# A change to a kernel

A Trainium2 kernel in Tile for eight cores. Each change is traced through the code before it is run; then its result is given, and at the end why.

## The inputs

From the reference program:

~~~python
kernel_name = 'mk_adaln_d1_jaxref_r4_58890e'
_drawn_inputs = setup_float32
def setup_float32(seed: int=0):
    np.random.seed(seed)
    _w = jnp.asarray
    def _L0_attn_setup():
        import jax, jax.numpy as jnp
        import numpy as np
        B, T, EMB, HEADS = (4, 512, 256, 16)
        CHUNK = EMB // HEADS
        key = jax.random.key(0)
        kx, kq, kk, kv, ku = jax.random.split(key, 5)
        s = CHUNK ** (-0.5)
        return {'x': jax.random.normal(kx, (B, T, EMB), jnp.float32), 'Wq': jax.random.normal(kq, (CHUNK, CHUNK), jnp.float32) * s, 'Wk': jax.random.normal(kk, (CHUNK, CHUNK), jnp.float32) * s, 'Wv': jax.random.normal(kv, (CHUNK, CHUNK), jnp.float32) * s, 'Wu': jax.random.normal(ku, (EMB, EMB), jnp.float32) * EMB ** (-0.5), 'bu': jnp.zeros((EMB,), jnp.float32)}
    _L0_attn_in = _L0_attn_setup()
    def _L0_ffn_setup():
        import jax, jax.numpy as jnp
        import numpy as np
        E = 16
        K = 4
        NG = 4
        TG = 2
        SCALE = 2.5
        NORM_TOPK = True
        H = 256
        I = 128
        SH_I = I * 2
        B, S = (2, 512)
        key = jax.random.key(0)
        ks = jax.random.split(key, 9)
        def w(k, shape, fan_in):
            return jax.random.normal(k, shape, jnp.float32) * (1.0 / np.sqrt(fan_in))
        return {'hidden_states': jax.random.normal(ks[0], (B, S, H), jnp.float32), 'gate_w': w(ks[1], (E, H), H), 'gate_bias': jnp.zeros((E,), jnp.float32), 'Wg': w(ks[2], (E, I, H), H), 'Wu': w(ks[3], (E, I, H), H), 'Wd': w(ks[4], (E, H, I), I), 'Ws_g': w(ks[5], (SH_I, H), H), 'Ws_u': w(ks[6], (SH_I, H), H), 'Ws_d': w(ks[7], (H, SH_I), SH_I)}
    _L0_ffn_in = _L0_ffn_setup()
    _L0_c = _w((lambda *s: np.random.randn(*s).astype(np.float32) * 0.05)(1, 256))
    _L0_wmod = _w((lambda *s: np.random.randn(*s).astype(np.float32) * 0.05)(256, 6 * 256) * 256 ** (-0.5))
    _d = {'L0_attn_x': _L0_attn_in['x'], 'L0_attn_Wq': _L0_attn_in['Wq'], 'L0_attn_Wk': _L0_attn_in['Wk'], 'L0_attn_Wv': _L0_attn_in['Wv'], 'L0_attn_Wu': _L0_attn_in['Wu'], 'L0_attn_bu': _L0_attn_in['bu'], 'L0_ffn_gate_w': _L0_ffn_in['gate_w'], 'L0_ffn_gate_bias': _L0_ffn_in['gate_bias'], 'L0_ffn_Wg': _L0_ffn_in['Wg'], 'L0_ffn_Wu': _L0_ffn_in['Wu'], 'L0_ffn_Wd': _L0_ffn_in['Wd'], 'L0_ffn_Ws_g': _L0_ffn_in['Ws_g'], 'L0_ffn_Ws_u': _L0_ffn_in['Ws_u'], 'L0_ffn_Ws_d': _L0_ffn_in['Ws_d'], 'L0_c': _L0_c, 'L0_wmod': _L0_wmod}
    _x0 = _d['L0_attn_x']
    _d['L0_attn_x'] = jax.random.normal(jax.random.fold_in(jax.random.key(0), 1), (1, 4096, 256), dtype=_x0.dtype)
    del _x0
    return _d
def setup_float32(seed=0):
    import zlib
    import numpy as np
    out = dict(_drawn_inputs(seed))
    spreads = {'L0_attn_bu': (0.0, 0.1), 'L0_ffn_gate_bias': (0.0, 0.1)}
    factors = {}
    for name, (base, spread) in spreads.items():
        noise = np.random.default_rng([zlib.crc32(name.encode()), seed]).standard_normal(out[name].shape)
        drawn = base * np.exp(spread * noise) if base else spread * noise
        out[name] = jnp.asarray(drawn.astype(out[name].dtype))
    for name, factor in factors.items():
        out[name] = (out[name] * factor).astype(out[name].dtype)
    return out
def setup_inputs():
    return {k: jnp.asarray(v).astype(jnp.bfloat16) for k, v in setup_float32(0).items()}
~~~

## The kernel

This version passes the check below. Parts that the changes do not touch are left out, as marked.

~~~python
import numpy as np
import ml_dtypes
from concourse import mybir, bass
from concourse.libnrt import (
    PhysicalAddress,
    get_dma_mask_from_physical,
    logical_to_physical_core_id,
)
ACT = mybir.ActivationFunctionType
ALU = mybir.AluOpType
AX = mybir.AxisListType
F32 = mybir.dt.float32
BF = mybir.dt.bfloat16
I32 = mybir.dt.int32
PE = mybir.EngineType.PE
POOL = mybir.EngineType.Pool
T, D, H, C = 4096, 256, 16, 16
NB = 32
NQ = 512
# ... lines 20 to 23 left out
def _consts():
    ident = np.eye(128, dtype=np.float32)
    bm = np.zeros((128, 8, 32), np.float32)
    for p in range(128):
        bm[p, p // 16, :16] = 1.0
    rep = np.zeros((128, 128), np.float32)
# ... lines 30 to 32 left out
    sel = np.zeros((128, 16, 128), np.float32)
# ... lines 34 to 43 left out
        m[r] = (p <= 8 * q + r).astype(np.float32)
    return m.astype(ml_dtypes.bfloat16)
def kernel(tc, ins, outs):
    nc = tc.nc
    V, S, G, P, SP = nc.vector, nc.scalar, nc.gpsimd, nc.tensor, nc.sync
    x = ins["L0_attn_x"]
    out = outs[0]
    cb_d = nc.inline_tensor(_consts(), name="cbf")
# ... lines 52 to 66 stand in the diff
        tc.psum_pool(name="psb", bufs=1) as psb,
        tc.psum_pool(name="psv", bufs=1) as psv,
    ):
        ALL = {PE, POOL, mybir.EngineType.Activation, mybir.EngineType.DVE, mybir.EngineType.SP}
        def tile_a():
            return psa.tile([128, 4, 512], F32, name="scA")
        def tile_b():
            return psb.tile([128, 3, 512], F32, name="scB")
        def tile_v():
            return psv.tile([128, 512], F32, name="pv")
        pieces = [[0, 15, 16, 17], [12, 13, 14], [18, 19, 20], [9, 10, 11], [21, 22, 23], [6, 7, 8], [24, 25, 26],
                  [3, 4, 5], [27, 28, 29], [1, 2], [30, 31]]
        batches = [[0], [1, 2], [3, 4], [5, 6], [7, 8], [9, 10]]
        where = {}
        for pi, pc in enumerate(pieces):
# ... lines 82 to 96 stand in the diff
            wqkv = cst.tile([16, 3, 16], BF, name="wqkv")
            for i, n in enumerate(["L0_attn_Wq", "L0_attn_Wk", "L0_attn_Wv"]):
                G.dma_start(out=wqkv[:, i, :], in_=ins[n][:, :])
            cw = cst.tile([128, 512 + 2048], BF, name="cw")
            S.dma_start(out=cw[:, 0:512], in_=cb_d[:, 0:512])
            ident = cw[:, 0:128]
# ... lines 103 to 127 stand in the diff
                if pi < 5:
                    if pi == 0:
                        ka = cst.tile([128, 8192], BF, name="KA")
                        ko = 0
                    KT[pi] = ka[:, ko : ko + 512 * len(pc)].rearrange("p (b g t) -> p b g t", g=4, t=128)
                    ko += 512 * len(pc)
                else:
                    KT[pi] = cst.tile([128, len(pc), 4, 128], BF, name=f"K{pi}")[:]
# ... lines 136 to 140 left out
            one11 = cst.tile([1, 128], BF, name="one11")
# ... lines 142 to 144 left out
            S.activation(out=warm[:], in_=warm[:], func=ACT.Exp)
            wkr = cst.tile([16, 2, 8, 32], BF, name="wkr")
            G.memset(wkr[:], 0.0)
            ql = cst.tile([128, 2, 8, 32], BF, name="ql")
            G.memset(ql[:], 0.0)
            wqr = cst.tile([16, 8, 16], BF, name="wqr")
            G.tensor_copy(out=wqr[:], in_=bc(wqkv[:, 0, :].unsqueeze(1), [16, 8, 16]))
            G.tensor_scalar(out=wkr[:, 0, :, 0:16], in0=bc(wqkv[:, 1, :].unsqueeze(1), [16, 8, 16]), scalar1=1.0 / 16, scalar2=None, op0=ALU.mult)
# ... lines 153 to 182 stand in the diff
            for k in range(2):
                P.matmul(pv0[:, k * 128 : (k + 1) * 128], lhsT=scb[:, k * 128 : (k + 1) * 128], rhs=one11[:], start=True, stop=True, skip_group_check=True)
            P.matmul(pv0[:, 256:512], lhsT=wqr[:].rearrange("p h c -> p (h c)"), rhs=wkr[:, 0].rearrange("p h c -> p (h c)"), start=True, stop=True, skip_group_check=True)
            cT = cst.tile([128, 2, 128], BF, name="cT")
            S.copy(out=cT[:], in_=pv0[:, 0:256].rearrange("p (k m) -> p k m", k=2))
            for j in range(4):
                for k in range(2):
# ... lines 190 to 297 stand in the diff
                for n, sn, dst in (("Wg", "Ws_g", wgT), ("Wu", "Ws_u", wuT)):
                    SP.dma_start_transpose(
                        out=dst[:, :, 0:16, :].rearrange("p k e i -> p k (e i)"),
                        in_=ins["L0_ffn_" + n].rearrange("e i h -> (e i) h"))
                    SP.dma_start_transpose(
                        out=dst[:, :, 16:18, :].rearrange("p k e i -> p k (e i)"), in_=ins["L0_ffn_" + sn][:, :])
                SP.dma_start_transpose(
                    out=wdT[:, 0:16, :].rearrange("p e d -> p (e d)").unsqueeze(1), in_=ins["L0_ffn_Wd"].rearrange("e h i -> (e h) i"))
                SP.dma_start_transpose(out=wdT[:, 16:18, :], in_=ins["L0_ffn_Ws_d"][:, :])
# ... lines 307 to 317 stand in the diff
                V.tensor_scalar(out=ab[:], in0=src, scalar1=-1.0, scalar2=None, op0=ALU.mult)
                V.tensor_tensor(out=ab[:], in0=src, in1=ab[:], op=ALU.max)
# ... lines 320 to 359 stand in the diff
                    V.tensor_copy(out=vl[:, k, 16:17], in_=uc[:, k : k + 1])
                V.memset(oh[:], 0.0)
                V.memset(oh[:, 16:17], 1.0)
            def fold_wuv(gs):
                pm = tile_b()
                for i, g in enumerate(gs):
                    P.matmul(pm[:, i, 0:256], lhsT=vl[:, g // 2, (g % 2) * 128 : (g % 2) * 128 + 128], rhs=wu_T[:, g // 2, :], start=True, stop=(g != 0))
                    if g == 0:
                        P.matmul(pm[:, i, 0:256], lhsT=oh[:], rhs=bu[:], start=False, stop=True)
                for i, g in enumerate(gs):
                    V.tensor_tensor(out=wuv[:, g, :], in0=pm[:, i, 0:256], in1=gaB[:], op=ALU.mult)
            def gb_diag():
# ... lines 372 to 374 left out
            def fold_wd(j):
                V.tensor_tensor(
                    out=wdT[:, 2 * j : 2 * j + 2, :], in0=wdT[:, 2 * j : 2 * j + 2, :],
                    in1=bc(gbB[:].unsqueeze(1), [128, 2, D]), op=ALU.mult)
# ... lines 379 to 388 left out
            chunks = [(g, kind, ch) for g in range(4) for kind, ch in gch]
            nch = len(gch)
# ... lines 391 to 429 left out
            def emit_pv(ci, pt, acc):
                g, kind, ch = chunks[ci]
                last = ci % nch == nch - 1
                for u in range(2):
                    for j, (s, hh) in enumerate(ch):
# ... lines 435 to 438 left out
                        nb_ = NQ - 16 * b
                        pi, jj = where[b]
                        P.matmul(
                            acc[32 * hh : 32 * hh + 32, 16 * b : NQ],
                            lhsT=VP[pi][:, jj, 4 * g + hh, :],
                            rhs=pt[:, j, off : off + nb_],
                            start=(b == 0), stop=last, tile_position=(0, 32 * hh), skip_group_check=True,
# ... lines 446 to 476 stand in the diff
                    scs[ci + 2] = emit_qk(ci + 2)
                emit_pv(ci, pt, acc)
                if ci % nch == nch - 1:
                    finish_group(acc)
            S.activation(out=warm[:], in_=warm[:], func=ACT.Silu)
            x1 = cst.tile([128, 4, D], F32, name="x1")
# ... lines 483 to 506 stand in the diff
            lg = tr_tile(F32)
            for t in range(4):
                for k in range(2):
                    P.matmul(lg[:, t * 16 : t * 16 + 16], lhsT=hT[:, k, t * 128 : (t + 1) * 128], rhs=gwT[:, k, :], start=(k == 0), stop=(k == 1), skip_group_check=True)
            sg = wk.tile([128, 4, 16], F32, name="sg")
            S.activation(out=sg[:], in_=lg[:, 0:64].rearrange("p (t e) -> p t e", t=4), func=ACT.Tanh, scale=0.5)
            V.tensor_scalar(out=sg[:], in0=sg[:], scalar1=0.5, scalar2=0.5, op0=ALU.mult, op1=ALU.add)
            sf = wk.tile([128, 4, 16], F32, name="sf")
# ... lines 515 to 556 left out
            V.tensor_reduce(out=sm[:], in_=cwt[:], axis=AX.X, op=ALU.add)
            V.tensor_scalar(out=sm[:], in0=sm[:], scalar1=1e-20, scalar2=None, op0=ALU.add)
            V.reciprocal(out=sm[:], in_=sm[:])
            cwb = wk.tile([128, 4, 16], BF, name="cwb")
            V.scalar_tensor_tensor(out=cwb[:], in0=cwt[:], scalar=2.5, in1=bc(sm[:], [128, 4, 16]), op0=ALU.mult, op1=ALU.mult)
            cwT_ps = tr_tile()
            for t in range(4):
# ... lines 564 to 619 stand in the diff
~~~

## The check

Each version is built for the chip and then run in the instruction-level simulator with its race detector on. The run must end, and the outputs must be finite and agree with the reference within bounds. A version can fail by a data race, a semaphore race, a deadlock, NaN or inf, wrong values, a read of memory that it has not written, or a refusal by the build. The simulator fills memory that was never written with NaN and refuses most reads of bytes that still belong to an earlier tile. Tile gives a tile its slot at its first write; tiles of one tag take their slots in the order in which the code first writes them, while other ready work may be reordered; a deadlock over slots is found when the kernel is built.

## Change 1, to the kernel above

~~~diff
--- before.py
+++ after.py
@@ -52,15 +52,13 @@
     mk_d = nc.inline_tensor(_masks(), name="cmask")
     def bc(ap, shape):
         return ap.to_broadcast(shape)
-    pid = SP.partition_id()
     with (
         tc.sbuf_pool(name="cst", bufs=1) as cst,
         tc.sbuf_pool(name="wk", bufs=2) as wk,
-        tc.sbuf_pool(name="wst", bufs=7) as wst,
+        tc.sbuf_pool(name="wst", bufs=24) as wst,
         tc.sbuf_pool(name="ppa", bufs=3) as ppa,
         tc.sbuf_pool(name="ppb", bufs=2) as ppb,
         tc.sbuf_pool(name="w1", bufs=1) as w1,
-        tc.sbuf_pool(name="xpool", bufs=5) as xpool,
         tc.sbuf_pool(name="qpool", bufs=8) as qpool,
         tc.sbuf_pool(name="hpool", bufs=1) as hpool,
         tc.psum_pool(name="psa", bufs=1) as psa,
@@ -82,15 +80,21 @@
             for j, b in enumerate(pc):
                 where[b] = (pi, j)
         with tc.manual_schedule(engines=ALL):
+            xp = {}
+            xall = cst.tile([128, 32, D], BF, name="XR")
+            def load_piece(pi):
+                pc = pieces[pi]
+                if pi == 0:
+                    SP.dma_start(out=xall[:, 0, :], in_=x[0, 0:128, :])
+                    pc = pc[1:]
+                SP.dma_start(
+                    out=xall[:, pc[0] : pc[-1] + 1, :],
+                    in_=x[0, pc[0] * 128 : (pc[-1] + 1) * 128, :].rearrange("(b p) d -> p b d", p=128),
+                )
+                xp[pi] = [xall[:, b, :] for b in pieces[pi]]
+            load_piece(0)
             crow = cst.tile([1, 256], BF, name="crow")
             S.dma_start(out=crow[:], in_=ins["L0_c"][:, :])
-            xq = cst.tile([128, 4, D], BF, name="xq")
-            SP.dma_start(
-                out=xq[:],
-                in_=x.rearrange("o (t p r) d -> (o r) p t d", r=8, p=128)[bass.ds(pid, 1)].rearrange(
-                    "o p t d -> (o p) t d"
-                ),
-            )
             wmod = cst.tile([128, 2, 1536], BF, name="wmod")
             wm = ins["L0_wmod"].rearrange("(k p) n -> p k n", p=128)
             S.dma_start(out=wmod[:, :, 0:512], in_=wm[:, :, 0:512])
@@ -103,25 +107,21 @@
             bm = cw[:, 128:384]
             rep = cw[:, 384:512]
             sel = cw[:, 512:2560].rearrange("p (e m) -> p e m", e=16)
-            xp = {}
-            def load_piece(pi):
-                pc = pieces[pi]
-                if pi == 0:
-                    t = cst.tile([128, 4, D], BF, name="xp0")
-                    SP.dma_start(out=t[:, 0, :], in_=x[0, 0:128, :])
-                    SP.dma_start(out=t[:, 1:4, :], in_=x[0, 15 * 128 : 18 * 128, :].rearrange("(b p) d -> p b d", p=128))
-                else:
-                    t = xpool.tile([128, 3, D], BF, name="xp")
-                    SP.dma_start(
-                        out=t[:, 0 : len(pc), :],
-                        in_=x[0, pc[0] * 128 : (pc[-1] + 1) * 128, :].rearrange("(b p) d -> p b d", p=128),
-                    )
-                xp[pi] = t
-            load_piece(0)
+            pid = SP.partition_id()
+            xq = cst.tile([128, 4, D], BF, name="xq")
+            SP.dma_start(
+                out=xq[:],
+                in_=x.rearrange("o (t p r) d -> (o r) p t d", r=8, p=128)[bass.ds(pid, 1)].rearrange(
+                    "o p t d -> (o p) t d"
+                ),
+            )
             load_piece(1)
             load_piece(2)
+            SP.dma_start(out=wmod[:, :, 512:1536], in_=wm[:, :, 512:1536])
             mask = cst.tile([128, 16], BF, name="mask")
             SP.dma_start(out=mask[:], in_=mk_d[bass.ds(pid, 1)].rearrange("o p m -> (o p) m"))
+            for pi in range(3, 11):
+                load_piece(pi)
             VP, KT = {}, {}
             for pi, pc in enumerate(pieces):
                 VP[pi] = cst.tile([128, len(pc), 16, 32], BF, name=f"V{pi}")
@@ -153,30 +153,55 @@
             G.tensor_copy(out=wkr[:, 1, :, 0:16], in_=bc(wqkv[:, 2, :].unsqueeze(1), [16, 8, 16]))
             for pi in (1, 2):
                 fill_v(G, pi)
-            def rstd_of(st, n, eng):
-                s, d, v, y, t, r, nb = (wst.tile([128, 8], F32, name="ln")[:, 0:n] for _ in range(7))
-                eng.tensor_tensor(out=d, in0=st[:, :, 1], in1=st[:, :, 4], op=ALU.subtract)
-                eng.tensor_tensor(out=v, in0=st[:, :, 2], in1=st[:, :, 5], op=ALU.add)
-                eng.tensor_tensor(out=s, in0=st[:, :, 1], in1=st[:, :, 4], op=ALU.add)
-                eng.tensor_scalar(out=v, in0=v, scalar1=1.0 / 256, scalar2=1e-5, op0=ALU.mult, op1=ALU.add)
-                eng.scalar_tensor_tensor(out=d, in0=d, scalar=0.25, in1=d, op0=ALU.mult, op1=ALU.mult)
-                eng.tensor_tensor(out=v, in0=v, in1=d, op=ALU.add)
-                eng.tensor_scalar(
-                    out=y.bitcast(I32), in0=v.bitcast(I32), scalar1=-0.5, scalar2=1597463007.0, op0=ALU.mult, op1=ALU.add
-                )
-                for it in range(2):
-                    dst = r if it == 1 else y
-                    eng.scalar_tensor_tensor(out=t, in0=y, scalar=-0.5, in1=y, op0=ALU.mult, op1=ALU.mult)
-                    eng.tensor_tensor(out=t, in0=t, in1=v, op=ALU.mult)
-                    eng.scalar_tensor_tensor(out=dst, in0=t, scalar=1.5, in1=y, op0=ALU.add, op1=ALU.mult)
-                eng.scalar_tensor_tensor(out=nb, in0=s, scalar=-0.5, in1=r, op0=ALU.mult, op1=ALU.mult)
-                return r, nb
+            gbias = cst.tile([1, 16], BF, name="gbias")
+            G.dma_start(out=gbias[:], in_=ins["L0_ffn_gate_bias"][None, :])
+            def ln_chain(st, n, want_nb=False):
+                def nt():
+                    return wst.tile([128, 8], F32, name="ln")[:, 0:n]
+                R = {}
+                d, v, sm_, w, y, yk, t = (nt() for _ in range(7))
+                R["mean"], R["r"] = nt(), nt()
+                fs = [
+                    lambda: V.tensor_tensor(out=d, in0=st[:, :, 1], in1=st[:, :, 4], op=ALU.subtract),
+                    lambda: V.tensor_tensor(out=v, in0=st[:, :, 2], in1=st[:, :, 5], op=ALU.add),
+                    lambda: V.scalar_tensor_tensor(out=d, in0=d, scalar=64.0, in1=d, op0=ALU.mult, op1=ALU.mult),
+                    lambda: V.tensor_tensor(out=sm_, in0=st[:, :, 1], in1=st[:, :, 4], op=ALU.add),
+                    lambda: V.scalar_tensor_tensor(out=w, in0=d, scalar=256 * 1e-5, in1=v, op0=ALU.add, op1=ALU.add),
+                    lambda: V.tensor_scalar(out=R["mean"], in0=sm_, scalar1=0.5, scalar2=None, op0=ALU.mult),
+                    lambda: V.tensor_scalar(
+                        out=y.bitcast(I32), in0=w.bitcast(I32), scalar1=-0.5, scalar2=1597463007.0, op0=ALU.mult, op1=ALU.add),
+                    lambda: V.tensor_tensor(out=t, in0=y, in1=y, op=ALU.mult),
+                    lambda: V.tensor_scalar(out=yk, in0=y, scalar1=-5.0, scalar2=None, op0=ALU.mult),
+                    lambda: V.tensor_tensor(out=w, in0=t, in1=w, op=ALU.mult),
+                    lambda: V.scalar_tensor_tensor(out=t, in0=w, scalar=-4.2, in1=w, op0=ALU.add, op1=ALU.mult),
+                    lambda: V.scalar_tensor_tensor(out=t, in0=t, scalar=7.0, in1=w, op0=ALU.add, op1=ALU.mult),
+                    lambda: V.scalar_tensor_tensor(out=R["r"], in0=t, scalar=-7.0, in1=yk, op0=ALU.add, op1=ALU.mult),
+                ]
+                if want_nb:
+                    R["nb"] = nt()
+                    fs.append(lambda: V.scalar_tensor_tensor(
+                        out=R["nb"], in0=sm_, scalar=-0.5, in1=R["r"], op0=ALU.mult, op1=ALU.mult))
+                return fs, R
+            def weave(main, fill, at):
+                for i, f in enumerate(main):
+                    f()
+                    if i in at and fill:
+                        fill.pop(0)()
+                while fill:
+                    fill.pop(0)()
             th = w1.tile([1, 256], F32, name="th")
             S.activation(out=th[:], in_=crow[:], func=ACT.Tanh, scale=0.5)
             sc_c = w1.tile([1, 256], F32, name="sc_c")
             scb = w1.tile([1, 256], BF, name="scb")
+            st = wk.tile([128, 8, 6], F32, name="st_k")
+            V.bn_stats(out=st[:, 4, :], in_=xp[0][0])
             V.scalar_tensor_tensor(out=sc_c[:], in0=th[:], scalar=1.0, in1=crow[:], op0=ALU.add, op1=ALU.mult)
+            V.bn_stats(out=st[:, 5, :], in_=xp[0][1])
             V.tensor_scalar(out=scb[:], in0=sc_c[:], scalar1=0.5, scalar2=None, op0=ALU.mult)
+            for j in range(2, 4):
+                V.bn_stats(out=st[:, 4 + j, :], in_=xp[0][j])
+            for t in range(4):
+                V.bn_stats(out=st[:, t, :], in_=xq[:, t, :])
             pa = tile_a()
             pb = tile_b()
             pv0 = tile_v()
@@ -190,108 +215,125 @@
                     P.matmul(pb[:, 0, j : j + 1], lhsT=wmod[:, k, 128 * j : 128 * j + 128], rhs=cT[:, k, 0:1], start=(k == 0), stop=(k == 1))
             for k in range(2):
                 P.matmul(pb[:, 1, 0:512], lhsT=cT[:, k, :], rhs=wmod[:, k, 0:512], start=(k == 0), stop=(k == 1))
-            st = wk.tile([128, 8, 6], F32, name="st_k")
-            for t in range(4):
-                V.bn_stats(out=st[:, t, :], in_=xq[:, t, :])
             bmA = cst.tile([128, 8, 16], BF, name="bmA")
-            V.tensor_tensor(
-                out=bmA[:], in0=pv0[:, 256:512].rearrange("p (h c) -> p h c", h=8)[:, :, 0:16],
-                in1=bm.rearrange("p (h c) -> p h c", h=8)[:, :, 0:16], op=ALU.mult)
-            for j in range(4):
-                V.bn_stats(out=st[:, 4 + j, :], in_=xp[0][:, j, :])
-            rq, nq_ = rstd_of(st, 8, V)
             mcol = cst.tile([128, 8], F32, name="mcol")
-            V.tensor_copy(out=mcol[:, 0:2], in_=pb[:, 0, 0:2])
-            V.tensor_scalar(out=mcol[:, 2:4], in0=pb[:, 0, 2:4], scalar1=1.0, scalar2=None, op0=ALU.add)
+            ch_, R0 = ln_chain(st, 8, want_nb=True)
+            weave(ch_, [
+                lambda: V.tensor_tensor(
+                    out=bmA[:], in0=pv0[:, 256:512].rearrange("p (h c) -> p h c", h=8)[:, :, 0:16],
+                    in1=bm.rearrange("p (h c) -> p h c", h=8)[:, :, 0:16], op=ALU.mult),
+                lambda: V.tensor_copy(out=mcol[:, 0:2], in_=pb[:, 0, 0:2]),
+                lambda: V.tensor_scalar(out=mcol[:, 2:4], in0=pb[:, 0, 2:4], scalar1=1.0, scalar2=None, op0=ALU.add),
+            ], (6, 9, 10))
+            rq, mq, nq_ = R0["r"], R0["mean"], R0["nb"]
             zq = w1.tile([128, 4, D], BF, name="zq")
-            def v_write(eng, pi, j, r, nb):
+            def v_write(eng, pi, j, r, mean, nb=None):
                 o = VP[pi][:, j, :, 0:16]
-                i_ = xp[pi][:, j, :].rearrange("p (h c) -> p h c", h=16)
+                i_ = xp[pi][j].rearrange("p (h c) -> p h c", h=16)
                 if eng is S:
                     S.activation(out=o, in_=i_, func=ACT.Identity, scale=r, bias=nb)
                 else:
-                    eng.tensor_scalar(out=o, in0=i_, scalar1=r, scalar2=nb, op0=ALU.mult, op1=ALU.add)
+                    eng.tensor_scalar(out=o, in0=i_, scalar1=mean, scalar2=r, op0=ALU.subtract, op1=ALU.mult)
             def k_dma(pi):
-                n = len(pieces[pi])
                 SP.dma_start_transpose(
                     out=KT[pi].rearrange("p b g t -> p (b g) t"), in_=VP[pi][:].rearrange("p b h c -> p (b h c)"))
-            for t in range(4):
-                V.tensor_scalar(out=zq[:, t, :], in0=xq[:, t, :], scalar1=rq[:, t : t + 1], scalar2=nq_[:, t : t + 1], op0=ALU.mult, op1=ALU.add)
-                v_write(S, 0, t, rq[:, 4 + t : 5 + t], nq_[:, 4 + t : 5 + t])
+            for t, eng in ((0, S), (1, G), (2, S), (3, G)):
+                v_write(eng, 0, t, rq[:, 4 + t : 5 + t], mq[:, 4 + t : 5 + t], nq_[:, 4 + t : 5 + t])
             k_dma(0)
+            zt = pa[:, 0:2, :].rearrange("p a b -> p (a b)").bitcast(BF)
+            zqT = hpool.tile([128, 2, NQ], BF, name="hT")
+            def zq_half(k):
+                for t in range(4):
+                    c = slice(k * 128, (k + 1) * 128)
+                    V.tensor_scalar(out=zq[:, t, c], in0=xq[:, t, c], scalar1=mq[:, t : t + 1], scalar2=rq[:, t : t + 1], op0=ALU.subtract, op1=ALU.mult)
+                    P.transpose(zt[:, k * 1024 + t * 128 : k * 1024 + (t + 1) * 128], zq[:, t, c], ident)
+            zq_half(0)
             V.scalar_tensor_tensor(
                 out=ql[:, :, :, 0:16],
                 in0=pb[:, 1, 256:512].rearrange("p (k h c) -> p k h c", k=2, h=8), scalar=1.0,
                 in1=bc(bmA[:].unsqueeze(1), [128, 2, 8, 16]), op0=ALU.add, op1=ALU.mult)
-            zt = pa[:, 0:2, :].rearrange("p a b -> p (a b)").bitcast(BF)
-            zqT = hpool.tile([128, 2, NQ], BF, name="hT")
+            V.tensor_scalar(out=zqT[:, 0, :], in0=zt[:, 0:512], scalar1=mcol[:, 2:3], scalar2=mcol[:, 0:1], op0=ALU.mult, op1=ALU.add)
+            Q = [qpool.tile([128, NQ], BF, name="Q") for _ in range(4)]
+            def q_mm(g, dst):
+                P.matmul(dst, lhsT=ql[:, g // 2].rearrange("p h c -> p (h c)")[:, (g % 2) * 128 : (g % 2) * 128 + 128], rhs=zqT[:, g // 2, :], start=True, stop=True)
+            q_mm(0, pa[:, 2, :])
+            V.tensor_copy(out=Q[0][:], in_=pa[:, 2, :])
+            zq_half(1)
+            S.activation(out=zqT[:, 1, :], in_=zt[:, 1024:1536], func=ACT.Identity, scale=mcol[:, 3:4], bias=mcol[:, 1:2])
+            modr = cst.tile([128, 1536], F32, name="modr")
+            rvr = cst.tile([128, 256], F32, name="rvr")
+            gbiasB = cst.tile([128, 16], F32, name="gbiasB")
+            S.copy(out=modr[:, 0:512], in_=pb[:, 1, :])
             for k in range(2):
-                for t in range(4):
-                    P.transpose(zt[:, k * 1024 + t * 128 : k * 1024 + (t + 1) * 128], zq[:, t, k * 128 : (k + 1) * 128], ident)
-            V.tensor_scalar(out=zqT[:, 0, :], in0=zt[:, 0:512], scalar1=mcol[:, 2:3], scalar2=mcol[:, 0:1], op0=ALU.mult, op1=ALU.add)
-            S.activation(out=zqT[:, 1, :], in_=zt[:, 1024:1536], func=ACT.Identity, scale=mcol[:, 3:4], bias=mcol[:, 1:2])
-            Q = []
-            for g in range(4):
-                dst = (pa[:, 2, :], pa[:, 3, :], pb[:, 2, :], pv0[:])[g]
-                P.matmul(dst, lhsT=ql[:, g // 2].rearrange("p h c -> p (h c)")[:, (g % 2) * 128 : (g % 2) * 128 + 128], rhs=zqT[:, g // 2, :], start=True, stop=True)
-                qt = qpool.tile([128, NQ], BF, name="Q")
-                if g % 2 == 0:
-                    V.tensor_copy(out=qt[:], in_=dst)
-                else:
-                    S.copy(out=qt[:], in_=dst)
-                Q.append(qt)
-            def prep_batch(bi):
-                fs = []
-                st_ = {}
-                def stats():
-                    st_["s"] = wk.tile([128, 8, 6], F32, name="st_k")
-                col = 0
-                cols = []
-                for pi in batches[bi]:
-                    for j in range(len(pieces[pi])):
-                        cols.append((pi, j, col))
-                        col += 1
-                n = col
-                for i, (pi, j, c) in enumerate(cols):
-                    def f(i=i, pi=pi, j=j, c=c):
-                        if i == 0:
-                            stats()
-                        V.bn_stats(out=st_["s"][:, c, :], in_=xp[pi][:, j, :])
-                    fs.append(f)
-                def newton():
-                    st_["r"] = rstd_of(st_["s"][:, 0:n, :], n, V)
-                fs.append(newton)
-                for pi, j, c in cols:
-                    def f(pi=pi, j=j, c=c):
-                        r, nb = st_["r"]
-                        v_write(V, pi, j, r[:, c : c + 1], nb[:, c : c + 1])
-                        if j == len(pieces[pi]) - 1:
+                P.matmul(pb[:, 2, :], lhsT=cT[:, k, :], rhs=wmod[:, k, 512:1024], start=(k == 0), stop=(k == 1))
+            for j in range(4):
+                for k in range(2):
+                    c0 = 768 + 128 * j
+                    P.matmul(pv0[:, j : j + 1], lhsT=wmod[:, k, c0 : c0 + 128], rhs=cT[:, k, 0:1], start=(k == 0), stop=(k == 1), skip_group_check=True)
+            P.matmul(pv0[:, 16:32], lhsT=one11[:], rhs=gbias[:], start=True, stop=True, skip_group_check=True)
+            P.matmul(pv0[:, 256:512], lhsT=rep[0:16, :], rhs=wkr[:, 1].rearrange("p h c -> p (h c)"), start=True, stop=True, skip_group_check=True)
+            S.copy(out=modr[:, 512:1024], in_=pb[:, 2, :])
+            S.copy(out=mcol[:, 4:8], in_=pv0[:, 0:4])
+            S.copy(out=gbiasB[:], in_=pv0[:, 16:32])
+            S.copy(out=rvr[:], in_=pv0[:, 256:512])
+            ready = {0}
+            def prep_lists(bi):
+                cols = [(pi, j) for pi in batches[bi] for j in range(len(pieces[pi]))]
+                n = len(cols)
+                stt = wk.tile([128, 8, 6], F32, name="st_k")
+                stats = [
+                    (lambda c=c, pi=pi, j=j: V.bn_stats(out=stt[:, c, :], in_=xp[pi][j])) for c, (pi, j) in enumerate(cols)
+                ]
+                chain, R = ln_chain(stt[:, 0:n, :], n)
+                writes = []
+                for c, (pi, j) in enumerate(cols):
+                    def f(c=c, pi=pi, j=j):
+                        last = j == len(pieces[pi]) - 1
+                        v_write(G if j == 1 else V, pi, j, R["r"][:, c : c + 1], R["mean"][:, c : c + 1])
+                        if last:
                             k_dma(pi)
                             ready.add(pi)
-                            if pi + 4 < len(pieces) :
-                                load_piece(pi + 4)
-                    fs.append(f)
-                return fs
-            ready = {0}
-            load_piece(3)
-            load_piece(4)
-            for f in prep_batch(1):
-                f()
+                    writes.append(f)
+                return stats, chain, writes
+            def prep_all():
+                stats, chain, writes = prep_lists(1)
+                for f in stats:
+                    f()
+                    yield
+                for bi in range(1, 6):
+                    nxt = prep_lists(bi + 1) if bi < 5 else ([], [], [])
+                    fill = list(nxt[0])
+                    for i, f in enumerate(chain):
+                        f()
+                        if i in (5, 6, 8, 9, 10, 11) and fill:
+                            fill.pop(0)()
+                            yield
+                    while fill:
+                        fill.pop(0)()
+                        yield
+                    for f in writes:
+                        f()
+                        yield
+                    stats, chain, writes = nxt
+            prep = prep_all()
+            for _ in range(6):
+                next(prep)
             for pi in range(3, 11):
                 fill_v(G, pi)
-            pend_prep = [f for bi in range(2, 6) for f in prep_batch(bi)]
             wu_T = cst.tile([128, 2, D], BF, name="wu_T")
             bu = cst.tile([1, D], BF, name="bu")
-            gbias = cst.tile([1, 16], BF, name="gbias")
             wgT = cst.tile([128, 2, 18, I], BF, name="wgT")
             wuT = cst.tile([128, 2, 18, I], BF, name="wuT")
             wdT = cst.tile([128, 18, D], BF, name="wdT")
             gwT = cst.tile([128, 2, 16], BF, name="gwT")
             def late_loads():
-                G.dma_start(out=wmod[:, :, 512:1536], in_=wm[:, :, 512:1536])
                 G.dma_start(out=bu[:], in_=ins["L0_attn_bu"][None, :])
                 G.dma_start(out=cw[:, 512:2560], in_=cb_d[:, 512:2560])
-                G.dma_start(out=gbias[:], in_=ins["L0_ffn_gate_bias"][None, :])
+            def last_mod():
+                pm = tile_b()
+                for k in range(2):
+                    P.matmul(pm[:, 0, 0:256], lhsT=cT[:, k, :], rhs=wmod[:, k, 1280:1536], start=(k == 0), stop=(k == 1))
+                V.tensor_copy(out=modr[:, 1280:1536], in_=pm[:, 0, 0:256])
             def weight_transposes():
                 SP.dma_start_transpose(out=wu_T[:], in_=ins["L0_attn_Wu"][:, :])
                 SP.dma_start_transpose(out=gwT[:], in_=ins["L0_ffn_gate_w"][:, :])
@@ -307,11 +349,9 @@
             gaB = cst.tile([128, D], F32, name="gaB")
             gbB = cst.tile([128, D], F32, name="gbB")
             gbI = cst.tile([128, 2, D], BF, name="gbI")
-            gbiasB = cst.tile([128, 16], F32, name="gbiasB")
             wuv = cst.tile([128, 4, D], BF, name="wuv")
             vl = w1.tile([128, 2, 256], BF, name="vl")
             oh = w1.tile([1, 128], BF, name="oh")
-            sab = cst.tile([128, 512], F32, name="sab")
             def clampg(dst, src):
                 ab = w1.tile([128, D], F32, name="cg")
                 sg_ = w1.tile([128, D], F32, name="cs")
@@ -320,40 +360,22 @@
                 V.tensor_scalar(out=sg_[:], in0=src, scalar1=0.0, scalar2=2.0, op0=ALU.is_ge, op1=ALU.mult)
                 V.tensor_scalar(out=sg_[:], in0=sg_[:], scalar1=-1.0, scalar2=None, op0=ALU.add)
                 V.scalar_tensor_tensor(out=dst[:], in0=ab[:], scalar=0.25, in1=sg_[:], op0=ALU.max, op1=ALU.mult)
-            def mod_rest():
-                pm = tile_b()
-                for i, n in ((0, 0), (1, 512), (2, 1024)):
-                    for k in range(2):
-                        P.matmul(pm[:, i, :], lhsT=cT[:, k, :], rhs=wmod[:, k, n : n + 512], start=(k == 0), stop=(k == 1))
-                V.tensor_copy(out=sab[:, 0:256], in_=pm[:, 0, 0:256])
-                V.tensor_scalar(out=sab[:, 256:512], in0=pm[:, 0, 256:512], scalar1=1.0, scalar2=None, op0=ALU.add)
-                clampg(gaB, pm[:, 1, 0:256])
-                clampg(gbB, pm[:, 2, 256:512])
             def mod_cols():
-                pm = tile_b()
-                for j in range(4):
-                    for k in range(2):
-                        c0 = 768 + 128 * j
-                        P.matmul(pm[:, 0, j : j + 1], lhsT=wmod[:, k, c0 : c0 + 128], rhs=cT[:, k, 0:1], start=(k == 0), stop=(k == 1))
-                P.matmul(pm[:, 1, 0:16], lhsT=one11[:], rhs=gbias[:], start=True, stop=True)
-                P.matmul(pm[:, 2, 0:256], lhsT=rep[0:16, :], rhs=wkr[:, 1].rearrange("p h c -> p (h c)"), start=True, stop=True)
-                V.tensor_copy(out=mcol[:, 4:6], in_=pm[:, 0, 0:2])
-                V.tensor_scalar(out=mcol[:, 6:8], in0=pm[:, 0, 2:4], scalar1=1.0, scalar2=None, op0=ALU.add)
-                V.tensor_copy(out=gbiasB[:], in_=pm[:, 1, 0:16])
+                V.tensor_scalar(out=mcol[:, 6:8], in0=mcol[:, 6:8], scalar1=1.0, scalar2=None, op0=ALU.add)
                 ut = w1.tile([128, 2, 8, 16], F32, name="ut")
                 uc = w1.tile([128, 2], F32, name="uc")
                 rvm = w1.tile([128, 8, 16], F32, name="rvm")
                 V.tensor_tensor(
-                    out=rvm[:], in0=pm[:, 2, 0:256].rearrange("p (h c) -> p h c", h=8)[:, :, 0:16],
+                    out=rvm[:], in0=rvr[:].rearrange("p (h c) -> p h c", h=8)[:, :, 0:16],
                     in1=bm.rearrange("p (h c) -> p h c", h=8)[:, :, 0:16], op=ALU.mult)
                 V.memset(vl[:], 0.0)
-                V.tensor_tensor(
+                V.scalar_tensor_tensor(
                     out=vl[:].rearrange("p k (h c) -> p k h c", h=8)[:, :, :, 0:16],
-                    in0=sab[:, 256:512].rearrange("p (k h c) -> p k h c", k=2, h=8),
-                    in1=bc(rvm[:].unsqueeze(1), [128, 2, 8, 16]), op=ALU.mult)
+                    in0=modr[:, 256:512].rearrange("p (k h c) -> p k h c", k=2, h=8), scalar=1.0,
+                    in1=bc(rvm[:].unsqueeze(1), [128, 2, 8, 16]), op0=ALU.add, op1=ALU.mult)
                 V.tensor_tensor(
                     out=ut[:],
-                    in0=sab[:, 0:256].rearrange("p (k h c) -> p k h c", k=2, h=8),
+                    in0=modr[:, 0:256].rearrange("p (k h c) -> p k h c", k=2, h=8),
                     in1=bc(rvm[:].unsqueeze(1), [128, 2, 8, 16]), op=ALU.mult)
                 V.tensor_reduce(out=uc[:], in_=ut[:].rearrange("p k h c -> p k (h c)"), axis=AX.X, op=ALU.add)
                 for k in range(2):
@@ -446,31 +468,52 @@
                         )
             On = []
             def finish_group(acc):
-                osb = wk.tile([128, NQ], F32, name="osb")
-                V.tensor_copy(out=osb[:], in_=acc[:])
-                rl = wk.tile([128, NQ], F32, name="rl")
-                V.stream_shuffle(rl[:], osb[:], [16] * 32)
-                V.reciprocal(out=rl[:], in_=rl[:])
+                ot = wk.tile([128, 16, 32], F32, name="ot")
+                V.transpose(ot[:].rearrange("p a b -> p (a b)"), acc[:])
+                rl = wk.tile([128, 16, 1], F32, name="rl")
+                V.reciprocal(out=rl[:], in_=ot[:, :, 16:17])
+                om = wk.tile([128, 16, 32], BF, name="om")
+                V.tensor_tensor(out=om[:], in0=ot[:], in1=bc(rl[:], [128, 16, 32]), op=ALU.mult)
                 on = qpool.tile([128, NQ], BF, name="Q")
-                V.tensor_tensor(out=on[:], in0=osb[:], in1=rl[:], op=ALU.mult)
+                V.transpose(on[:], om[:].rearrange("p a b -> p (a b)"))
                 On.append(on)
             NCH = len(chunks)
-            side = {nch + 2: [late_loads, weight_transposes], nch + 5: [mod_rest], nch + 9: [mod_cols], nch + 13: [lambda: fold_wuv([0, 1])],
-                    nch + 17: [lambda: fold_wuv([2, 3])], 2 * nch + 1: [gb_diag]}
+            side = {4: [late_loads], nch + 1: [lambda: clampg(gaB, modr[:, 512:768])], nch + 3: [mod_cols],
+                    nch + 6: [lambda: fold_wuv([0, 1])], nch + 10: [lambda: fold_wuv([2, 3])], nch + 13: [last_mod],
+                    nch + 15: [lambda: clampg(gbB, modr[:, 1280:1536])], 2 * nch + 1: [gb_diag]}
             for j in range(9):
-                side[2 * nch + 4 + 2 * j] = [lambda j=j: fold_wd(j)]
+                side[2 * nch + 3 + 2 * j] = [lambda j=j: fold_wd(j)]
+            def alloc_recv():
+                rv_ = cst.tile([128, 32, D], BF, name="XR")
+                recv.extend(rv_[:, 8 * t : 8 * t + 8, :] for t in range(4))
+            def clear_recv(t):
+                V.memset(recv[t].rearrange("p r d -> p (r d)").bitcast(F32), 0.0)
+            recv = []
+            assert 3 * nch not in side
+            side[3 * nch] = [alloc_recv]
+            for t in range(4):
+                side[3 * nch + 2 + 2 * t] = [lambda t=t: clear_recv(t)]
             scs = {0: emit_qk(0), 1: emit_qk(1)}
             acc = None
+            prepping = True
             for ci in range(NCH):
                 if ci % nch == 0:
                     acc = tile_v()
                 pt = emit_exp(ci, scs.pop(ci))
-                if pend_prep:
-                    for _ in range(min(4, len(pend_prep))):
-                        pend_prep.pop(0)()
-                    need = {where[b][0] for c in chunks[ci : ci + 5] for s, _ in c[2] for b in s}
-                    while not need <= ready:
-                        pend_prep.pop(0)()
+                if ci == 1:
+                    qp = tile_b()
+                    for g in range(1, 4):
+                        q_mm(g, qp[:, g - 1, :])
+                        S.copy(out=Q[g][:], in_=qp[:, g - 1, :])
+                n_ = 0
+                while prepping:
+                    need = {where[b][0] for c in chunks[ci : ci + 5] for s_, _ in c[2] for b in s_}
+                    if n_ >= 4 and need <= ready:
+                        break
+                    n_ += 1
+                    if next(prep, "end") == "end":
+                        prepping = False
+                        weight_transposes()
                 for f in side.get(ci, []):
                     f()
                 if ci + 2 < NCH:
@@ -483,24 +526,30 @@
             st2 = wk.tile([128, 8, 6], F32, name="st_k")
             ap_ = tile_a()
             for t in range(4):
-                a_ = ap_[:, t, 0:256]
-                for g in range(4):
-                    P.matmul(a_, lhsT=On[g][:, t * 128 : (t + 1) * 128], rhs=wuv[:, g, :], start=(g == 0), stop=(g == 3), skip_group_check=True)
-            for t in range(4):
-                a_ = ap_[:, t, 0:256]
-                V.tensor_tensor(out=x1[:, t, :], in0=a_, in1=xq[:, t, :], op=ALU.add)
-                V.bn_stats(out=st2[:, t, :], in_=x1[:, t, :])
-            r2, n2 = rstd_of(st2[:, 0:4, :], 4, V)
+                P.matmul(ap_[:, t, 0:256], lhsT=ident, rhs=xq[:, t, :], start=True, stop=False)
+                for g in range(3):
+                    P.matmul(ap_[:, t, 0:256], lhsT=On[g][:, t * 128 : (t + 1) * 128], rhs=wuv[:, g, :], start=False, stop=False)
+            for t in range(4):
+                P.matmul(ap_[:, t, 0:256], lhsT=On[3][:, t * 128 : (t + 1) * 128], rhs=wuv[:, 3, :], start=False, stop=True)
+                V.bn_stats(out=st2[:, t, :], in_=ap_[:, t, 0:256])
+            fs, R2 = ln_chain(st2[:, 0:4, :], 4, want_nb=True)
+            for f in fs:
+                f()
             z2 = w1.tile([128, 4, D], BF, name="zq")
             hT = hpool.tile([128, 2, NQ], BF, name="hT")
             zp = tile_b()
             zt2 = zp[:, 0:2, :].rearrange("p a b -> p (a b)").bitcast(BF)
             for t in range(4):
-                V.tensor_scalar(out=z2[:, t, :], in0=x1[:, t, :], scalar1=r2[:, t : t + 1], scalar2=n2[:, t : t + 1], op0=ALU.mult, op1=ALU.add)
-                for k in range(2):
+                if t % 2 == 0:
+                    V.tensor_scalar(out=z2[:, t, :], in0=ap_[:, t, 0:256], scalar1=R2["mean"][:, t : t + 1], scalar2=R2["r"][:, t : t + 1], op0=ALU.subtract, op1=ALU.mult)
+                else:
+                    S.activation(out=z2[:, t, :], in_=ap_[:, t, 0:256], func=ACT.Identity, scale=R2["r"][:, t : t + 1], bias=R2["nb"][:, t : t + 1])
+            for k in range(2):
+                for t in (0, 1, 2, 3):
                     P.transpose(zt2[:, k * 1024 + t * 128 : k * 1024 + (t + 1) * 128], z2[:, t, k * 128 : (k + 1) * 128], ident)
-            for k in range(2):
-                V.tensor_scalar(out=hT[:, k, :], in0=zt2[:, k * 1024 : k * 1024 + 512], scalar1=mcol[:, 6 + k : 7 + k], scalar2=mcol[:, 4 + k : 5 + k], op0=ALU.mult, op1=ALU.add)
+            V.tensor_scalar(out=hT[:, 0, :], in0=zt2[:, 0:512], scalar1=mcol[:, 6:7], scalar2=mcol[:, 4:5], op0=ALU.mult, op1=ALU.add)
+            S.activation(out=hT[:, 1, :], in_=zt2[:, 1024:1536], func=ACT.Identity, scale=mcol[:, 7:8], bias=mcol[:, 5:6])
+            S.copy(out=x1[:], in_=ap_[:, :, 0:256])
             def tr_tile(dt=BF):
                 t = tile_v()
                 return t[:].bitcast(BF) if dt == BF else t
@@ -564,56 +613,88 @@
                 P.transpose(cwT_ps[0:16, t * 128 : (t + 1) * 128], cwb[:, t, :], ident)
             cwT = w1.tile([16, NQ], BF, name="cwT")
             V.tensor_copy(out=cwT[:], in_=cwT_ps[0:16, 0:512])
-            acts = []
+            EA = tile_a()
+            EB = tile_b()
+            yp01 = [EB[:, 2, 0:256], tile_v()[:, 0:256]]
+            def slot(i):
+                return (EA[:, 0:2, :], EA[:, 2:4, :], EB[:, 0:2, :])[i % 3]
+            fin = [cst.tile([128, D], BF, name=f"fin{t}") for t in range(4)]
+            def down_h(yp, t, first):
+                for k in range(2):
+                    P.matmul(yp, lhsT=hT[:, k, t * 128 : (t + 1) * 128], rhs=gbI[:, k, :], start=(first and k == 0), stop=False, skip_group_check=True)
+            def down(yp, t, e, a, last):
+                P.matmul(yp, lhsT=a[:, t * 128 : (t + 1) * 128], rhs=wdT[:, e, :], start=False, stop=last, skip_group_check=True)
+            def final(yp, t):
+                V.tensor_tensor(out=fin[t][:], in0=yp, in1=x1[:, t, :], op=ALU.add)
             order = [16, 17] + list(range(16))
-            for n_, e in enumerate(order):
-                hp = tile_a() if n_ % 2 == 0 else tile_b()
+            steps = [16, 17]
+            for e in range(0, 16, 2):
+                steps += [(e, e + 1), e, e + 1]
+            down_h(yp01[0], 0, True)
+            down_h(yp01[1], 1, True)
+            acts, cwf = [], {}
+            pend = []
+            for n_, e in enumerate(steps):
+                hp = slot(n_)
+                if isinstance(e, tuple):
+                    for j in range(2):
+                        P.matmul(hp[:, j, :], lhsT=sel[0:16, e[j], :], rhs=cwT[:], start=True, stop=True)
+                    cf = wk.tile([128, 2, NQ], BF, name="cwf")
+                    S.copy(out=cf[:], in_=hp)
+                    cwf[e[0]], cwf[e[1]] = cf[:, 0, :], cf[:, 1, :]
+                    continue
                 for j, w in enumerate((wgT, wuT)):
                     for k in range(2):
                         P.matmul(hp[:, j, :], lhsT=w[:, k, e, :], rhs=hT[:, k, :], start=(k == 0), stop=(k == 1))
-                if e < 16:
-                    P.matmul(hp[:, 2, :], lhsT=sel[0:16, e, :], rhs=cwT[:], start=True, stop=True)
                 sl = wk.tile([128, NQ], BF, name="sl")
                 S.activation(out=sl[:], in_=hp[:, 0, :], func=ACT.Silu)
-                if n_ % 3 == 0:
-                    at = cst.tile([128, 3, 16, 32], BF, name=f"V{1 + n_ // 3}")
-                a = at[:, n_ % 3].rearrange("p h c -> p (h c)")
+                i = len(acts)
+                if i % 3 == 0:
+                    at = cst.tile([128, 3, 16, 32], BF, name=f"V{1 + i // 3}")
+                a = at[:, i % 3].rearrange("p h c -> p (h c)")
                 if e < 16:
                     tt = wk.tile([128, NQ], BF, name="tt")
                     V.tensor_tensor(out=tt[:], in0=hp[:, 1, :], in1=sl[:], op=ALU.mult)
-                    V.tensor_tensor(out=a, in0=hp[:, 2, :], in1=tt[:], op=ALU.mult)
+                    V.tensor_tensor(out=a, in0=tt[:], in1=cwf[e], op=ALU.mult)
                 else:
                     V.tensor_tensor(out=a, in0=hp[:, 1, :], in1=sl[:], op=ALU.mult)
                 acts.append((e, a))
-            fin = cst.tile([128, 4, D], BF, name="fin")
-            for t in range(4):
-                yp = tile_v()[:, 0:D]
-                for k in range(2):
-                    P.matmul(yp, lhsT=hT[:, k, t * 128 : (t + 1) * 128], rhs=gbI[:, k, :], start=(k == 0), stop=False)
+                pend.append((e, a))
+                if len(pend) > 2:
+                    for t in range(2):
+                        down(yp01[t], t, *pend[0], False)
+                    pend.pop(0)
+            for i, (e, a) in enumerate(pend):
+                for t in range(2):
+                    down(yp01[t], t, e, a, i == len(pend) - 1)
+            for t in range(2):
+                final(yp01[t], t)
+            for t in range(2, 4):
+                yp = EA[:, t, 0:256]
+                down_h(yp, t, True)
                 for i, (e, a) in enumerate(acts):
-                    P.matmul(yp, lhsT=a[:, t * 128 : (t + 1) * 128], rhs=wdT[:, e, :], start=False, stop=(i == len(acts) - 1))
-                V.tensor_tensor(out=fin[:, t, :], in0=yp, in1=x1[:, t, :], op=ALU.add)
-        recv = cst.tile([128, 8192], BF, name="KA")[:].rearrange("p (t r d) -> p t r d", t=4, r=8)
-        G.memset(recv, 0.0)
-        with tc.collective(replica_groups=[list(range(8))], shared_outs=[recv], sems=1) as cc:
+                    down(yp, t, e, a, i == 17)
+                final(yp, t)
+        with tc.collective(replica_groups=[list(range(8))], shared_outs=recv, sems=4) as cc:
             for arm in tc.SwitchCoreId([POOL]):
                 rank = arm.logical % 8
                 base = arm.logical - rank
                 dst = logical_to_physical_core_id(base, arm.node_id_4)
                 if rank == 0:
-                    cc.wait_entry_barrier(synchronizes=[recv])
+                    cc.wait_entry_barrier(synchronizes=recv)
                     total = 0
                     for r in range(1, 8):
                         src = logical_to_physical_core_id(base + r, arm.node_id_4)
-                        total += 4 * get_dma_mask_from_physical(src, dst).bit_count()
-                    G.tensor_copy(out=recv[:, :, 0, :], in_=fin[:])
-                    cc.wait_inc(cc.sems[0], total, acquire=[recv])
+                        total += get_dma_mask_from_physical(src, dst).bit_count()
+                    for t in range(4):
+                        G.tensor_copy(out=recv[t][:, 0, :], in_=fin[t][:])
+                        cc.wait_inc(cc.sems[t], total, acquire=[recv[t]])
                 else:
                     pa_ = PhysicalAddress.from_phys(dst, node_id=arm.node_id_4)
                     for t in range(4):
                         cc.remote_dma(
-                            recv[:, t, rank, :], fin[:, t, :], remote_sem=cc.sems[0], pid=pa_.pnc, routing_id=pa_.rid,
+                            recv[t][:, rank, :], fin[t][:], remote_sem=cc.sems[t], pid=pa_.pnc, routing_id=pa_.rid,
                             dma_engine_mask=get_dma_mask_from_physical(arm.pa.phys, dst))
         for t in range(4):
             SP.dma_start(
-                out=out[0, t * 1024 : (t + 1) * 1024, :].rearrange("(p r) d -> p r d", r=8), in_=recv[:, t, :, :])
+                out=out[0, t * 1024 : (t + 1) * 1024, :].rearrange("(p r) d -> p r d", r=8), in_=recv[t])
~~~

### Trace

1. The hunks in order.
   - Pools: `wst` goes from 7 to 24 buffers and `xpool` goes. `pid` moves inside the schedule.
   - One tile `XR` [128,32,256] BF holds all of x. The load of `wmod[:, :, 512:1536]` moves to SP, and pieces 3 to 10 are loaded up front.
   - `rstd_of` becomes `ln_chain` with `weave`.
   - The prologue is reordered. It fills `modr`, `rvr`, `gbiasB` and `mcol[:,4:8]` from `pb` and `pv0`. Only Q[0] is made before the loop.
   - Preparation becomes a generator. `last_mod` is new and `mod_rest` is gone.
   - `finish_group` uses 32x32 transposes. The `side` indices change, and Q[1..3] are made at ci=1.
   - `recv` takes the `XR` tag and is cleared by V.
   - The tail adds x through PE, splits EA/EB into three slots, makes four `fin` tiles and uses four semaphores.

2. Loads. Piece 0 writes `xall[:,0]` and, after `pc = pc[1:]`, `xall[:,15:18]`. Piece 1 writes 12:15 and piece 10 writes 30:32. Every load's range is contiguous and the ranges are disjoint, so `xp[pi]` views are written before use. `pid` is set before its two uses.

3. Does the new `ln_chain` compute the same quantity?
   - With half means and M2 sums, `w` = 64d² + v + 256e-5 = 256(var+eps).
   - With u = w·y², the result is (((u−4.2)u+7)u−7)·(−5y) = y(35−35u+21u²−5u³). At u=1 that is 16y, and 16/sqrt(w) is the wanted rstd.
   - A 3.4% guess gives δ near 0.07 in u, and the error is of order δ⁴, about 1e-5. The means and `nb` = −mean·r agree.
   - The in-place `out=w, in0=t, in1=w` is elementwise on the same bytes.

4. `ln` slots. Batch 0 writes 10 tiles and each later batch 9. Batch 1 brings it to 19. Batch 2 takes 5 more and then reuses batch 0's, whose last readers (S and G writes of piece 0, V writes of `zq`) stand earlier on every queue. For `st_k` with two slots, batch 2's statistics go to batch 0's slot, since chain 1's fills begin at i=5. Chain 0 read its statistics at ops 0, 1 and 3, so that slot is free.

5. Prologue banks.
   - `zt` halves lie in banks 0 and 1 of `pa`, and `q_mm(0)` uses bank 2. `pb[:,2,:]` has its own two-matmul group.
   - In `pv0`, columns 0:4 each finish k=0 and k=1 before the next start, so a bank-wide bit clear hits no open sum. Overwriting `pv0[:,256:512]` follows the `bmA` read, a dependency Tile tracks.
   - `modr` gets 0:1024 here and 1280:1536 in `last_mod`. Readers touch 0:512, 512:768 and 1280:1536. Columns 1024:1280 are neither written nor read. `mcol[:,6:8]` gets its +1 once, in `mod_cols` at nch+3.

6. Generator. Six `next` calls run the six statistics of batch 1 only; previously batch 1 was completely written before the loop. Do `emit_qk(0)` and `emit_qk(1)` then read an unwritten KT?
   - The chunk list is in left-out lines. Widths are 512−16b, so a 512-column bank holds {0}, {15,17}, {16}, {14,18} and so on: 17 sets by 4 heads, 68 banks.
   - If the sets follow the order of `pieces`, chunk 0 (4 banks) is {0} and chunk 1 (3 banks) is {15,17}, both piece 0. Chunk 2 is emitted at ci=0, after `need` over chunks 0 to 4 is ready. The order is not printed, but nothing printed contradicts it.
   - Writes follow `fill_v` for pieces 3 to 10. `k_dma` comes after the last write of each piece, including G's j==1.

7. End of generator. About 52 steps remain at four or more per chunk, so it ends inside group 0. `weight_transposes` thus precedes `fold_wuv` at nch+6 and `fold_wd` at 2nch+3. All transposes sit on SP, one stream.

8. `tile_b` in the loop; there is one slot.
   - At ci=1 `qp` needs chunk 1's scores released. If chunk kinds alternate A, B, `emit_exp(1)` has just read B and chunk 2 is A, so no blockage. Were chunk 2 B, the copies on S would sit ahead of its exp, a cycle; the former odd offsets 5, 9, 13, 17 fit odd = B.
   - `fold_wuv` moves to nch+6 and nch+10, even offsets. There `scs[ci+1]` would be a live B tile. PE waits for exp(ci+1) on ACT. That exp needs a QK issued earlier and a pt slot whose readers are earlier `emit_pv` calls. Only V reads `pm`, and no printed ACT instruction in between waits on it. The result is a stall and no cycle. Left-out lines of `emit_exp` cannot be checked.

9. `finish_group`. `V.transpose` of acc gives ot[32hh+q%32, q//32, c], so `ot[:,:,16:17]` is the denominator. The multiply broadcasts over c, and the second transpose on BF restores the layout. The Trainium skill, on the VectorE page, describes DVE transpose as 32x32 blocks, which is what is wanted. One PSUM input is legal. Row 16 stays 1, for the `uc` term. Q tag: 4+4 tiles in 8 slots.

10. `XR` reuse. `clear_recv(0)` at 3nch+2 is the first write of `rv_`. The last readers of `xall` are preparation writes on V and G, all emitted in group 0. The tile is released by then. 4×1024 F32 covers 16 KiB.

11. Space, in KiB: cst about 143.6 (V 32, K 32, XR 16, weights 27, `modr` 6 and others), pt pools 18 if shaped as the score tiles, qpool 8, w1 10.3, wk 15.8, hpool 2, wst 0.75: about 198 plus small hidden tags. The SBUF page gives about 208 usable. The total cannot be closed, but it has room.

12. Tail.
    - `ap_` has one bank per t. The identity matmul starts, and On[3] stops before `bn_stats`. `x1` is copied from `ap_` before EA's first write.
    - Slots: n_=0,1,2 give EA 0:2, EA 2:4, EB 0:2; n_=25 gives EA 2:4. `yp01` lives in EB bank 2 and in `pv`; no other start falls in those banks, so no partial sum is cleared.
    - `pend` flushes 18 experts per t, with stop on the last. `cwf` carries the former bank-2 values, exact in BF. EA[:,2] and EA[:,3] restart after slot 1's reads, which Tile orders.

13. Collective. Each `sems[t]` now receives one DMA from each of 7 sources, and `total` drops its factor 4 to match. `acquire=[recv[t]]` covers each view. The barrier lists all four views, after the V memsets. G's copy to row 0 does not overlap remote rows 1 to 7.

14. Weighing. No printed line yields a certain fault. The riskiest new access is `pm` in `fold_wuv` at an even offset against a live B tile, closed by exp(ci+1) waiting on nothing after `pm`; next is KT in chunk 1, which rests on hidden chunk order. The forecast is a pass, with deadlock the chief alternative.

Verdict before the run: it passes the check (chance of passing: 71 in 100).

### Result

The version passed the check.

## Why change 1 passed

A near version read memory that it had not written, or went out of bounds:

~~~text
concourse.bass_interp.WorkerFailure: Worker process crashed during simulation: 2 (exit code 1), 4 (exit code 1), 5 (exit code 1), 7 (exit code 1), 8 (exit code 1)
Worker 2 raised RuntimeError: Attempt to read data for sbuf tensor KA_2531 (id: 324) accessed memory that's potentially conflicting with
- KA_173 (line 133, id: 24)
(The other workers' errors are in this exception's `raised`, and on stderr.)
~~~

From that version to this one (the hunks that bear on the fault; 8 others are left out):

~~~diff
--- before.py
+++ after.py
@@ -486,5 +483,15 @@
                     nch + 15: [lambda: clampg(gbB, modr[:, 1280:1536])], 2 * nch + 1: [gb_diag]}
             for j in range(9):
-                side[2 * nch + 4 + 2 * j] = [lambda j=j: fold_wd(j)]
+                side[2 * nch + 3 + 2 * j] = [lambda j=j: fold_wd(j)]
+            def alloc_recv():
+                rv_ = cst.tile([128, 32, D], BF, name="XR")
+                recv.extend(rv_[:, 8 * t : 8 * t + 8, :] for t in range(4))
+            def clear_recv(t):
+                V.memset(recv[t].rearrange("p r d -> p (r d)").bitcast(F32), 0.0)
+            recv = []
+            assert 3 * nch not in side
+            side[3 * nch] = [alloc_recv]
+            for t in range(4):
+                side[3 * nch + 2 + 2 * t] = [lambda t=t: clear_recv(t)]
             scs = {0: emit_qk(0), 1: emit_qk(1)}
             acc = None
@@ -669,6 +676,4 @@
                     down(yp, t, e, a, i == 17)
                 final(yp, t)
-        rv_ = cst.tile([128, 8192], BF, name="KA")[:].rearrange("p (t r d) -> p t r d", t=4, r=8)
-        recv = [rv_[:, t] for t in range(4)]
         with tc.collective(replica_groups=[list(range(8))], shared_outs=recv, sems=4) as cc:
             for arm in tc.SwitchCoreId([POOL]):
~~~

Each core ends with `SP.dma_start(... in_=recv[t])`, whatever its rank. Only rank 0 has the rows of `recv` filled, by one `G.tensor_copy` and seven remote writes for each `recv[t]`. A core of rank 1 to 7 sends `fin[t]` away and writes nothing into its own `recv`. Its final read therefore depends on a local write of the whole buffer.

In this version that write is `V.memset(recv[t]...bitcast(F32), 0.0)`. It runs four times, 1024 F32 (4 KiB per partition) each, covering the 16 KiB of the second `XR` tile.

The near version took `rv_` from the tag `KA`, and `with tc.collective` followed with no clear. The message says that reading `KA_2531` touched bytes potentially conflicting with `KA_173`. `KA_173` is the old K tile `ka`, and the only later tile printed under that tag is `rv_`, so `KA_2531` is `rv_`. The reading instruction is not named, but the only printed instructions that read `recv` are the output DMAs, and on cores of rank above 0 nothing had written it. Five workers are listed as crashed; how worker numbers map to ranks is not printed.

The deciding rule, that most reads of bytes that still belong to an earlier tile are refused, is the checker's and shows in the message. The earlier passing kernel also reused `KA`, but `G.memset(recv, 0.0)` protected it. The near version's effect on a chip was not run.

The trace in hindsight. The forecast was right. Steps 10 and 13 come nearest to the deciding line: step 10 shows that the clears cover 16 KiB and follow the last readers of `xall`, and step 13 puts the barrier after them. Neither says why the clears are needed, namely that ranks 1 to 7 read an otherwise unwritten `recv` in the last loop. Step 14 ranked `pm` in `fold_wuv` first instead.

Steps 6 and 8 rested on the left-out chunk order and `emit_exp`. The pass settles for this check that K is written before chunk 1 reads it, that `pm` causes no cycle, and that the space of step 11 suffices.

To carry over. When a receive buffer of a collective moves to another tag or loses its memset, check on the cores that receive nothing which instruction writes each byte under the new tile before the common output DMA reads it.
